# A change to a kernel

A Trainium2 kernel in raw Bass. Each change is traced through the code before it is run; then its result is given, and at the end why.

## The inputs

From the reference program:

~~~python
kernel_name = 'mk_macaron_d2_jaxref_r8_f7df9a'
~~~

The reference program's inputs, by name, type and shape:

~~~text
L0_attn_x: float32 [2, 1024, 256]
L0_attn_ln1_g: float32 [256]
L0_attn_ln1_b: float32 [256]
L0_attn_ln2_g: float32 [256]
L0_attn_ln2_b: float32 [256]
L0_attn_tm_decay: float32 [256]
L0_attn_tm_first: float32 [256]
L0_attn_tm_mk: float32 [1, 1, 256]
L0_attn_tm_mv: float32 [1, 1, 256]
L0_attn_tm_mr: float32 [1, 1, 256]
L0_attn_Wk: float32 [256, 256]
L0_attn_Wv: float32 [256, 256]
L0_attn_Wr: float32 [256, 256]
L0_attn_Wo: float32 [256, 256]
L0_attn_cm_mk: float32 [1, 1, 256]
L0_attn_cm_mr: float32 [1, 1, 256]
L0_attn_Wkey: float32 [1024, 256]
L0_attn_Wval: float32 [256, 1024]
L0_attn_Wcr: float32 [256, 256]
L0_ffn_gate_w: float32 [256, 8]
L0_ffn_w_gate: float32 [8, 256, 176]
L0_ffn_w_up: float32 [8, 256, 176]
L0_ffn_w_down: float32 [8, 176, 256]
L0_ffn_sw_gate: float32 [256, 352]
L0_ffn_sw_up: float32 [256, 352]
L0_ffn_sw_down: float32 [352, 256]
L1_attn_W_in: float32 [768, 256]
L1_attn_b_in: float32 [768]
L1_attn_W_out: float32 [256, 256]
L1_attn_b_out: float32 [256]
L1_ffn_gate_w: float32 [256, 32]
L1_ffn_wg: float32 [32, 256, 96]
L1_ffn_wu: float32 [32, 256, 96]
L1_ffn_wd: float32 [32, 96, 256]
L1_ffn_sg: float32 [256, 192]
L1_ffn_su: float32 [256, 192]
L1_ffn_sd: float32 [192, 256]
~~~

## The kernel

This version passes the check below. Parts that the changes do not touch are left out, as marked.

~~~python
import math
from contextlib import ExitStack
import concourse.bass as bass
from concourse import mybir
F32 = mybir.dt.float32
F32R = mybir.dt.float32r
I32 = mybir.dt.int32
ACT = mybir.ActivationFunctionType
ALU = mybir.AluOpType
AX = mybir.AxisListType
P = 128
D = 256
KD = D // P
BATCH, SEQ = 2, 1024
NTOK = BATCH * SEQ
BT = 512
NB = NTOK // BT
NT = BT // P
TT = NTOK // P
ST = SEQ // P
EPS = 1e-5
BIG = 16384.0
ROUND = 8388608.0
# ... lines 24 to 29 stand in the diff
        self.part = width // parts
        self.down_at = 2 * KD * width
        self.EW = self.down_at + parts * D
        self.TILES = (NTOK * top + experts * (P - 1)) // P
        self.PAIRS = -(-self.TILES // 2)
        self.ROWS = 2 * self.PAIRS * P
        self.NG = NT * top
        self.early = [min(self.PAIRS, (top * (t + 1) + experts) // 2) for t in range(TT)]
    def tiles_in(self, i):
        return min(2, self.TILES - 2 * i)
LY = [Layer(8, 2, 176, 2), Layer(32, 6, 96, 1)]
LAYER = [LY[0], LY[0], LY[1], LY[1]]
PAIR0 = [0, LY[0].PAIRS, 2 * LY[0].PAIRS, 2 * LY[0].PAIRS + LY[1].PAIRS]
GATHER0 = [0, NB * LY[0].NG, 2 * NB * LY[0].NG, 2 * NB * LY[0].NG + NB * LY[1].NG]
SH0, SH1 = 3, 2
CW0 = 3 * D
H1 = LY[1].H
# ... lines 47 to 52 left out
SETS = ["k1", "k1p", "k2", "q1", "q1p", "ss", "q2", "rn", "v1", "v2"]
WCOL = {"k1": 0, "k1p": 1, "k2": 2, "q1": 3, "q1p": 4, "q2": 5, "v1": 6, "v2": 7}
TAKEN = {"k1": 1, "k1p": 2, "q1": 3, "q1p": 4, "rn": 5, "v1": 6, "v2": 7}
class Chunk:
    def __init__(self, i, kind, f, b, c, n, bank, group, prods):
# ... lines 58 to 64 stand in the diff
        first = len(table)
        for c in range(n):
            if kind != "c":
                prods[0] += 1
            table.append(Chunk(len(table), kind, f, b, c, n, banks[c % len(banks)], group[0], prods[0]))
        runs[key] = (table[first:], group[0])
        group[0] += 1
    for b, banks in enumerate(((2, 2, 6), (2, 6, 2), (6, 2, 6), (2, 6, 2))):
        add(("s", 0, b), "s0", 0, b, SH0, banks)
    for b in range(NB):
        add(("c", b), "c", None, b, HID, (2, 3))
    for b, banks in enumerate(((2, 2, 2), (2, 6, 2), (6, 2, 6), (2, 6, 2))):
# ... lines 77 to 83 stand in the diff
def stage_chunks(s):
    return RUN["c", s - 2][0] if 2 <= s < 2 + NB else []
STAGES = 2 + NB
DRAIN = [ch for b in range(NB) for ch in RUN["s", 1, b][0]]
def program(nc, x_in, w0s, w0e, wsq, wa0, w1, wsh1, win, wout, gate0, gate1, vecs, rope, bcol, brow, ident_in, tri_in, cvec_in, xd, yd, out):
    place = [32 * -(-nc.sbuf_base // 32)]
    def sb(name, shape, dt, at=None):
        size = 4
        for n in shape[1:]:
            size *= n
        if at is None:
            at = place[0]
            place[0] += 32 * -(-size // 32)
        return nc.alloc_sbuf_tensor_at(name, shape, dt, offset=at)
    def area(at):
        upto = [at]
        def inside(name, shape, dt):
            n = 4 * math.prod(shape[1:])
            at = upto[0]
            upto[0] += 32 * -(-n // 32)
            return sb(name, shape, dt, at)
        return inside, upto
    with ExitStack() as ctx:
        def sem(name):
            return ctx.enter_context(nc.semaphore(name))
        ident = sb("ident", [P, P], F32)
# ... lines 110 to 126 left out
        eq = [sb(f"eq{i}", [P, NT, 32], F32) for i in range(2)]
        v8 = sb("v8", [P, TT, 8], F32)
        tot = sb("tot", [P, 2, TT], F32)
# ... lines 130 to 135 stand in the diff
        emap = sb("emap", [1, P], I32)
        wt = sb("wt", [P, TT, 8], F32)
        slot_of = sb("slot_of", [P, TT, 8], I32)
# ... lines 139 to 143 left out
        XT = sb("XT", [P, TT, D], F32)
        xnt = sb("xnt", [P, TT, D], F32)
        w_at = place[0]
# ... lines 147 to 149 left out
        r2_at = place[0]
        place[0] += 38912
        r1_at = place[0]
        W0E = sb("W0E", [P, LY[0].E, LY[0].EW], F32)
        tb_at = place[0]
        xd_in = sb("xd_in", [P, X_RING, 2, D], F32)
# ... lines 156 to 161 stand in the diff
        G = sb("G", [P, G_RING, D], F32)
        assert place[0] <= nc.sbuf_usable_end, (place[0], nc.sbuf_usable_end)
        stage = sb("stage", [P, 3, CW0], F32, tb_at)
        xt_at = tb_at + 4 * X_RING * 2 * D
        raw_wa = [sb("raw_wa0", [P, SQW], F32, tb_at + 4 * 3 * CW0)]
        assert tb_at + 4 * (3 * CW0 + SQW) <= s_at
        inside, upto = area(r2_at + NB * 4 * KD * BT * 2)
# ... lines 169 to 171 left out
        inside, upto = area(s_at)
        S0 = inside("S0", [P, 2, BT], F32)
        HL0 = inside("HL0", [P, 2, 2, BT], F32R)
        assert upto[0] <= tb_end
        SR = sb("SR", [P, 2, NT, D], F32, tb_at)
        inside, upto = area(r2_at)
        XA = inside("XA", [P, 2, NT, D], F32)
# ... lines 179 to 186 left out
        XH, XP = {}, {}
# ... lines 188 to 190 left out
        inside, upto = area(r1_at)
        OPC = [inside(f"OPC{i}", [P, 2, KD, BT], F32R) for i in range(2)]
        XH[1, 0] = inside("XH1_0", [P, 2, KD, BT], F32R)
        XH[1, 1] = inside("XH1_1", [P, 2, KD, BT], F32R)
        Hb.append(inside("Hb1", [P, KD, BT + 1], F32))
        assert upto[0] <= tb_at
        XH[1, 2] = sb("XH1_2", [P, 2, KD, BT], F32R, kw_at)
        XH[1, 3] = sb("XH1_3", [P, 2, KD, BT], F32R, r2_at)
        inside, upto = area(w_at)
        WE = inside("WE", [P, LY[1].E * LY[1].EW], F32)
        WS1 = inside("WS1", [P, SH1 * 2 * EWS], F32R)
        ring_at = upto[0]
# ... lines 203 to 205 left out
        inside, upto = area(r1_at)
# ... lines 207 to 214 left out
        assert upto[0] <= tb_at
        qt_at = upto[0]
        QT = inside("QT", [P, 2, KD, BT], F32)
        KB = inside("KB", [P, 2, KD, BT], F32)
        SQ = inside("SQ", [P, KD, BT], F32)
# ... lines 220 to 225 stand in the diff
        inside, upto = area(r1_at)
        S1 = inside("S1", [P, 2, BT], F32)
        HL1 = inside("HL1", [P, 2, 2, BT], F32R)
        stage1 = inside("stage1", [P, SH1, EWS], F32)
        early_ring = [inside(f"XHe{i}", [P, 2, KD, BT], F32R) for i in range(2)]
        for b in range(NB):
# ... lines 232 to 239 stand in the diff
        TX, TGU, THT, TY = 0, 1, 3, 7
        def twofold(f, q):
            return f >= 2
        def norm_bank(n):
            return A_BANK if n + 3 >= NB else B_BANK
        def freed(f, q):
            return max(q - 1, PAIR0[f]) if twofold(f, q) else q
        def up_bank(f, q):
            return A_BANK if twofold(f, q) and q % 2 else TGU
        def down_bank(f, q):
# ... lines 250 to 264 stand in the diff
                        [at(p, 4 * H1, D, H1) for p in range(2)])
            at = lambda part, a, n: WH[:, (2 * ch.c + part) * SQW + a:(2 * ch.c + part) * SQW + a + n]
            return ([[at(p, k * P, P) for p in range(2)] for k in range(KD)], None, [at(p, D, D) for p in range(2)])
# ... lines 268 to 273 left out
            return slice(b * NT, (b + 1) * NT)
        consts_in, consts_ready, raw_in = sem("consts_in"), sem("consts_ready"), sem("raw_in")
        x_landed = [sem(f"x_landed{b}") for b in range(NB)]
# ... lines 277 to 294 stand in the diff
                self.zed = sem("rt_zed")
                self.score = sem("rt_score")
                self.mask = sem("rt_mask")
                self.ranked = sem("rt_ranked")
                self.slots = sem("rt_slots")
                self.ecol = sem("rt_ecol")
                self.erow = sem("rt_erow")
                self.emap = sem("rt_emap")
                self.wt = sem("rt_wt")
        class ChunkSems:
            def __init__(self):
                self.gu = sem("ck_gu")
                self.silu = sem("ck_silu")
                self.prod = sem("ck_prod")
                self.hi = sem("ck_hi")
                self.lo = sem("ck_lo")
                self.down = sem("ck_down")
                self.sum = sem("ck_sum")
        class TileSems:
            def __init__(self):
                self.turned = sem("tl_turned")
                self.xT = sem("tl_xT")
                self.gu = sem("tl_gu")
                self.silu = sem("tl_silu")
# ... lines 319 to 324 stand in the diff
                self.sent = [sem(f"tl_sent{i}") for i in range(Y_RING)]
        class Mix0Sems:
            def __init__(self):
                self.aff1 = sem("a0_aff1")
                self.aff2 = sem("a0_aff2")
                self.dl1 = sem("a0_dl1")
                self.dl2 = sem("a0_dl2")
                self.mk = sem("a0_mk")
                self.mr = sem("a0_mr")
                self.mv = sem("a0_mv")
                self.pk = sem("a0_pk")
                self.pr = sem("a0_pr")
                self.pv = sem("a0_pv")
                self.po = sem("a0_po")
                self.kw = sem("a0_kw")
                self.sg = sem("a0_sg")
                self.narg = sem("a0_narg")
                self.ex = sem("a0_ex")
                self.wm = sem("a0_wm")
                self.xa = sem("a0_xa")
                self.ckm = sem("a0_ckm")
                self.crm = sem("a0_crm")
                self.psr = sem("a0_psr")
                self.sr = sem("a0_sr")
                self.xx = sem("a0_xx")
                self.edge = [sem("a0_edge1"), sem("a0_edge2")]
        class AttnSems:
            def __init__(self):
                self.made = sem("at_made")
                self.taken = sem("at_taken")
                self.krot = sem("at_krot")
                self.k2 = sem("at_k2")
                self.squares = sem("at_squares")
                self.std = sem("at_std")
                self.qrot = sem("at_qrot")
                self.q2 = sem("at_q2")
                self.wo = sem("at_wo")
                self.y = sem("at_y")
                self.add = sem("at_add")
                self.rn = sem("at_rn")
# ... lines 365 to 372 left out
        RT, CK, TL, A0, A1 = RouteSems(), ChunkSems(), TileSems(), Mix0Sems(), AttnSems()
# ... lines 374 to 378 left out
        def sent_upto(eng, n):
            for i in range(Y_RING):
                eng.wait_ge(TL.sent[i], 16 * len(range(i, n, Y_RING)))
# ... lines 382 to 385 left out
        def _(sp):
            for dst, src in ((ident, ident_in), (vec, vecs), (cvec, cvec_in)):
                sp.dma_start(dst[:], src).then_inc(consts_in, 16)
# ... lines 389 to 395 left out
            for i in range(SPLIT0):
                src, _, _, n = pieces[i]
                sp.dma_start(stage[:, i, 0:n], src).then_inc(raw_landed[i], 16)
            rows, left = NTOK, LY[0].ROWS
            while left:
                n = min(rows, left)
                sp.dma_start(xd[0][LY[0].ROWS - left:LY[0].ROWS - left + n], x_in[0:n]).then_inc(filled[0], 16)
# ... lines 403 to 407 left out
            def tiles(f, between=None):
                ly = LAYER[f]
                q0, q1 = PAIR0[f], PAIR0[f] + ly.PAIRS
# ... lines 411 to 466 left out
        def _(pool):
# ... lines 468 to 472 left out
            def shared_weights(i):
                _, dst, start, n = pieces[i]
# ... lines 475 to 499 left out
            def gather(f, t):
                ly = LAYER[f]
                sent_upto(pool, PAIR0[f] + ly.early[t])
                for m in range(t * ly.K, (t + 1) * ly.K):
                    _, k, n = gather_of(f, m)
# ... lines 505 to 519 left out
            for i in range(SPLIT0, SPLIT1):
                _, dst, start, n = pieces[i]
# ... lines 522 to 534 left out
            for s in range(1, STAGES):
# ... lines 536 to 545 left out
                if 0 <= b2 < NB:
# ... lines 547 to 552 left out
                    pool.wait_ge(T2_NORM.rows, NT * (b2 + 1))
# ... lines 554 to 585 left out
        def _(pe):
            mm = nc.tensor.matmul
            def turn(norm, b, src, bank):
                pe.wait_ge(norm.rows, NT * (b + 1))
# ... lines 590 to 593 left out
            def logits(f, b, bank):
                ly = LAYER[f]
                pe.wait_ge(F_NORM[f].lo, b + 1)
# ... lines 597 to 602 left out
            def rank(f, b, bank):
                E = LAYER[f].E
# ... lines 605 to 610 left out
                upto = ps[:, bank, NT * E:(2 * NT - 1) * E].rearrange("p (t e) -> p t e", t=NT - 1)
                mm(upto, ones, now[:, 1:NT, 0:E], start=True, stop=False)
                mm(ps[:, bank, NT * E:(2 * NT - 1) * E], ones, half((NT - 1) * E), start=False, stop=True)
                mm(ps[:, bank, (2 * NT - 1) * E:2 * NT * E], ones, nxt[:, 0, 0:E], start=True, stop=False)
# ... lines 615 to 620 stand in the diff
                    if ch.first:
                        pe.wait_ge(w_ready, SPLIT1)
                    pe.wait_ge(T2_NORM.lo, ch.b + 1)
                    x = OPC[ch.b % 2]
                else:
                    if ch.first:
                        pe.wait_ge(w_ready, SPLIT0 if ch.kind == "s0" else SPLIT2)
                    pe.wait_ge(F_NORM[ch.f].lo, ch.b + 1)
                    x = XH[ch.f, ch.b]
                for old in ahead:
                    if old.kind == "c":
                        pe.wait_ge(CK.silu, old.i + 1)
                    else:
                        pe.wait_ge(CK.prod, old.prods)
                gate, up, _ = halves(ch)
# ... lines 636 to 641 left out
                last.then_inc(CK.gu, 1)
            def down(ch):
                if ch.first:
                    pe.wait_ge(CK.sum, ch.group)
                    for h in range(2):
                        mm(ps[:, YB + h, :], one[64:P, 0:1].broadcast_to([64, P]), tri[64:P, 0:64].unsqueeze(1).broadcast_to([64, 8, 64]), start=True, stop=False)
                pe.wait_ge(CK.lo, ch.i + 1)
# ... lines 649 to 653 left out
                last.then_inc(CK.down, 1)
# ... lines 655 to 660 left out
            def shared(f, b):
                chunks = RUN["s", f, b][0]
                for i, ch in enumerate(chunks):
                    gate_up(ch, taken_over(ch))
                    if i >= 1:
# ... lines 666 to 676 stand in the diff
                ly = LAYER[f]
# ... lines 678 to 683 stand in the diff
                    for a in range(ly.tiles_in(q - q0)):
                        for k in range(KD):
                            last = nc.tensor.transpose(ps[:, TX, (2 * a + k) * P:(2 * a + k + 1) * P],
                                                       xd_in[:, q % X_RING, a, k * P:(k + 1) * P], ident[:, :])
                    last.then_inc(TL.turned, 1)
# ... lines 689 to 694 stand in the diff
                            last = nc.tensor.transpose(ps[0:ly.part, hth, n * P:(n + 1) * P],
                                                       hid[:, q % 2, a, c * ly.part:(c + 1) * ly.part], ident[:, :])
                    last.then_inc(TL.hturned, 1)
                def up(q):
                    i = q - q0
# ... lines 700 to 706 left out
                    pe.wait_ge(TL.xT, q + 1)
                    pe.wait_ge(TL.hid, freed(f, q))
                    bank = up_bank(f, q)
                    for a in range(ly.tiles_in(i)):
                        for k in range(KD):
                            dst = ps[:, bank + a, 0:2 * ly.H] if f < 2 else ps[:, bank, a * 2 * ly.H:(a + 1) * 2 * ly.H]
                            last = mm(dst, xT[:, q % 2, a, k, :], flat[:, bass.ds(expert[2 * q + a] + k * 2 * ly.H, 2 * ly.H)],
                                      start=(k == 0), stop=(k == KD - 1))
                    last.then_inc(TL.gu, 1)
                def down_rows(q):
# ... lines 717 to 722 stand in the diff
                                      flat[0:ly.part, bass.ds(expert[2 * q + a] + ly.down_at + c * D, D)],
                                      start=(c == 0), stop=(c == ly.parts - 1))
                    last.then_inc(TL.down, 1)
                pe.wait_ge(RT.emap, f + 1)
                turned(q0)
# ... lines 728 to 752 left out
            def first_prepare():
                chunks = [ch for b in range(NB) for ch in RUN["s", 0, b][0]]
                def turned(b):
                    if b:
                        pe.wait_ge(F_NORM[0].hi, b)
                    turn(F_NORM[0], b, xnt, B_BANK)
                def first_logits(b):
                    pe.wait_ge(F_NORM[0].hi, b + 1)
                    if b:
                        pe.wait_ge(RT.zed, b)
                    E = LY[0].E
# ... lines 764 to 772 left out
                def chunk(k):
                    if k == 2:
                        pe.wait_ge(F_NORM[0].hi, NB)
# ... lines 776 to 804 left out
            def route_logits(b):
                pe.wait_ge(F_NORM[2].hi, b + 1)
                E = LY[1].E
# ... lines 808 to 967 left out
            def project_out(s):
# ... lines 969 to 971 left out
                for h in range(ST // 2):
                    for i in range(2):
                        a = ((2 * h + i) % NT) * P
                        dst = ps[:, h, i * D:(i + 1) * D]
# ... lines 976 to 978 left out
            def logits_of(b):
                pe.wait_ge(F_NORM[3].hi, b + 1)
                E = LY[1].E
# ... lines 982 to 1053 left out
        def _(act):
            fn = nc.scalar.activation
# ... lines 1056 to 1058 left out
            def rows(norm, b, src):
                act.wait_ge(norm.scale, b + 1)
                for a in range(NT):
                    t = b * NT + a
                    fn(xnt[:, t, :], src[:, a, :], ACT.Identity, bias=rs[:, 2, t:t + 1], scale=rs[:, 1, t:t + 1]).then_inc(norm.rows, 1)
            def high(f, b, bank):
                act.wait_ge(F_NORM[f].turned, b + 1)
                fn(XH[f, b][:, 0], ps[:, bank:bank + 2, :], ACT.Copy).then_inc(F_NORM[f].hi, 1)
            def score(f, b, bank):
                E = LAYER[f].E
# ... lines 1069 to 1074 left out
            def silu(ch):
# ... lines 1076 to 1078 left out
                fn(S_of[ch.kind][0:ch.H, ch.i % 2, :], ps[0:ch.H, ch.bank, :], ACT.Silu).then_inc(CK.silu, 1)
            def hidden(ch):
                if ch.kind == "c":
                    act.wait_ge(CK.silu, ch.i + 1)
                else:
                    act.wait_ge(CK.prod, ch.prods)
                if ch.i >= 2:
                    act.wait_ge(CK.down, ch.i - 1)
                fn(HL_of[ch.kind][0:ch.H, 0, ch.i % 2, :], S_of[ch.kind][0:ch.H, ch.i % 2, :], ACT.Copy).then_inc(CK.hi, 1)
# ... lines 1088 to 1094 left out
            def first_prepare():
# ... lines 1096 to 1098 left out
                def plain(b):
                    act.wait_ge(F_NORM[0].turned, b + 1)
                    fn(XP[b][:, :, :], ps[:, B_BANK:B_BANK + 2, :], ACT.Copy).then_inc(F_NORM[0].hi, 1)
                def split_high(b):
                    act.wait_ge(F_NORM[0].hi, b + 1)
                    fn(XH[0, b][:, 0], XP[b][:, :, :], ACT.Copy).then_inc(x_split, 1)
# ... lines 1105 to 1133 left out
            def route_plain(b):
                act.wait_ge(F_NORM[2].turned, b + 1)
                fn(X2[b][:, :, :], ps[:, TURN2:TURN2 + 2, :], ACT.Copy).then_inc(F_NORM[2].hi, 1)
            def route_split(b):
                act.wait_ge(F_NORM[2].hi, b + 1)
                if b >= 2:
                    act.wait_ge(CK.gu, RUN["s", 2, b - 2][0][-1].i + 1)
                fn(XH[2, b][:, 0], X2[b][:, :, :], ACT.Copy).then_inc(x_split, 1)
# ... lines 1142 to 1149 left out
            def prepare2():
# ... lines 1151 to 1154 left out
                act.wait_ge(sh1_in, 16 * SH1)
                for c in range(SH1):
                    fn(WS1[:, 2 * c * EWS:(2 * c + 1) * EWS], stage1[:, c, :], ACT.Copy).then_inc(hi_split, 1)
# ... lines 1158 to 1163 left out
                score(2, 3, TURN2)
                shared(2, 1)
                route_split(2)
# ... lines 1167 to 1172 stand in the diff
                hth = THT if f < 2 else 2
                def turned(q):
                    act.wait_ge(TL.turned, q + 1)
                    if q >= 2:
                        act.wait_ge(TL.gu, q - 1)
                    m = ly.tiles_in(q - q0)
                    fn(xT[:, q % 2, 0:m].rearrange("p a k t -> p (a k t)"), ps[:, TX, 0:m * D], ACT.Copy).then_inc(TL.xT, 1)
                def hturned(q):
                    act.wait_ge(TL.hturned, q + 1)
# ... lines 1182 to 1188 stand in the diff
                        act.wait_ge(TL.hturned, q - 1)
                    m = ly.tiles_in(q - q0)
                    bank = up_bank(f, q)
                    if f < 2:
                        src = ps[:, bank:bank + m, 0:ly.H]
                    else:
                        src = ps[:, bank, 0:2 * m * ly.H].rearrange("p (a u h) -> p a u h", a=m, u=2)[:, :, 0, :]
                    fn(hid[:, q % 2, 0:m, 0:ly.H], src, ACT.Silu).then_inc(TL.silu, 1)
                turned(q0)
                for q in range(q0, q1):
                    if q + 1 < q1:
                        turned(q + 1)
                    if f < 2:
                        if q > q0:
                            hturned(q - 1)
                        if between:
                            between(q - q0)
                        gate(q)
                    else:
# ... lines 1208 to 1216 stand in the diff
                    act.wait_ge(A0.xx, b - 1)
                for a in range(first, end):
                    t = b * NT + a
                    fn(XA[:, b % 2, a, :], XT[:, t, :], ACT.Identity, bias=lead[:, 4, a:a + 1], scale=lead[:, 2, a:a + 1])
                    fn(xnt[:, t, :], XT[:, t, :], ACT.Identity, bias=lead[:, 5, a:a + 1], scale=lead[:, 3, a:a + 1]).then_inc(T1_NORM.rows, 1)
            def affine(norm, b, which, gain, shift, bank, free, done):
                if b:
                    act.wait_ge(free, b)
                if b % 2:
                    fn(Hb[which][:, :, 0:1], Hb[which][:, :, BT:BT + 1], ACT.Copy).then_inc(A0.edge[which], 1)
                else:
                    fn(Hb[which][:, :, 0:1], zeros[:, :].unsqueeze(2), ACT.Copy).then_inc(A0.edge[which], 1)
# ... lines 1229 to 1240 left out
            def powers(b1):
                act.wait_ge(A0.pr, b1 + 1)
                fn(SG[:, :, :], ps[:, A_BANK:A_BANK + 2, :], ACT.Tanh, scale=0.5).then_inc(A0.sg, 1)
                act.wait_ge(A0.narg, b1 + 1)
                fn(KW[:, :, :], Tm[:, :, :], ACT.Exp, scale=-1.0)
                fn(Tm[:, :, :], Tm[:, :, :], ACT.Exp).then_inc(A0.ex, 1)
# ... lines 1247 to 1256 left out
            def mixing():
                stream = []
                sent_upto(act, PAIR0[1])
                for s in range(1, STAGES):
# ... lines 1261 to 1263 left out
                    for j in range(max(8, len(chunks))):
# ... lines 1265 to 1272 left out
                        if j == 0 and 0 <= b2 - 1 < NB:
                            act.wait_ge(A0.psr, b2)
                            if b2 - 1 >= 2:
                                act.wait_ge(CK.sum, GROUP["c", b2 - 3] + 1)
# ... lines 1277 to 1290 left out
                        if j == 5 and t2:
                            act.wait_ge(A0.ckm, b2 + 1)
                            if b2 >= 2:
                                act.wait_ge(CK.gu, RUN["c", b2 - 2][0][-1].i + 1)
                            fn(OPC[b2 % 2][:, 0], M[2][:, :, :], ACT.Copy).then_inc(T2_NORM.hi, 1)
# ... lines 1296 to 1313 left out
            def flipped(b, bank):
                act.wait_ge(AT_NORM.turned, b + 1)
                if b >= 2:
                    A1.ready(act, b - 2, "v2")
                fn(XF[:, b % 2], ps[:, bank:bank + 2, :], ACT.Copy).then_inc(AT_NORM.hi, 1)
# ... lines 1319 to 1327 left out
            def keys(g):
# ... lines 1329 to 1333 left out
                fn(KB[:, g % 2, 1, :], ps[:, bank("k2"), :], ACT.Identity, bias=col("k2")).then_inc(A1.k2, 1)
                act.wait_ge(A1.k2, g + 1)
                act.wait_ge(A1.krot, g + 1)
                fn(SQ[:, :, :], KB[:, g % 2], ACT.Square).then_inc(A1.squares, 1)
# ... lines 1338 to 1342 left out
                fn(RN[:, :], ps[:, bank("ss"), 0:NT], ACT.Sqrt).then_inc(A1.std, 1)
                A1.ready(act, g, "q2")
                fn(QT[:, g % 2, 1, :], ps[:, bank("q2"), :], ACT.Identity, bias=col("q2")).then_inc(A1.q2, 1)
            def plain(b):
# ... lines 1347 to 1349 left out
                fn(X32[:, :, :], ps[:, B_BANK:B_BANK + 2, :], ACT.Copy).then_inc(F_NORM[3].hi, 1)
            def split_high(b):
                fn(XH[3, b][:, 0], ps[:, B_BANK:B_BANK + 2, :], ACT.Copy).then_inc(RT.zed, 1)
# ... lines 1353 to 1355 left out
            def window():
# ... lines 1357 to 1380 left out
                rows(F_NORM[3], 3, XT[:, tiles_of(3), :])
                score(3, 2, A_BANK + 1)
                plain(3)
                split_high(3)
# ... lines 1385 to 1390 stand in the diff
            tiles(0, lead_in)
            lead_out()
            mixing()
# ... lines 1394 to 1399 left out
        def _(dve):
            tt, ts, stt, copy = nc.vector.tensor_tensor, nc.vector.tensor_scalar, nc.vector.scalar_tensor_tensor, nc.vector.tensor_copy
            class Steps:
                def __init__(self):
                    self.n = 0
                def do(self, ins):
                    self.n += 1
                    ins.then_inc(dv, 1)
                def sync(self):
                    dve.wait_ge(dv, self.n)
# ... lines 1410 to 1419 left out
            def stats(norm, b, src):
                moments(b, src)
                ts(rs[:, 0, tiles_of(b)], mv[:, tiles_of(b), 1], EPS, None, ALU.add).then_inc(norm.var, 1)
            def offsets(norm, b, root=False):
# ... lines 1424 to 1427 left out
                stt(rs[:, 2, tiles_of(b)], mv[:, tiles_of(b), 0], -1.0, rs[:, 1, tiles_of(b)], ALU.mult, ALU.mult).then_inc(norm.scale, 1)
            def lead_stats(b):
                if b:
                    dve.wait_ge(T1_NORM.rows, NT * b)
# ... lines 1432 to 1438 left out
                ts(lead[:, 1, :], lead[:, 1, :], EPS, None, ALU.add).then_inc(T1_NORM.var, 1)
            def lead_offsets(b):
                dve.wait_ge(T1_NORM.inv, b + 1)
# ... lines 1442 to 1444 left out
                stt(lead[:, 5, :], mv[:, tiles_of(b), 0], -1.0, lead[:, 3, :], ALU.mult, ALU.mult).then_inc(T1_NORM.scale, 1)
            def low(f, b, bank):
                dve.wait_ge(F_NORM[f].hi, b + 1)
                tt(XH[f, b][:, 1], ps[:, bank:bank + 2, :], XH[f, b][:, 0].bitcast(F32), ALU.subtract).then_inc(F_NORM[f].lo, 1)
            def zed(f, b, bank):
                E = LAYER[f].E
# ... lines 1451 to 1454 left out
                tt(sc[:, tiles_of(b), 0:E], logit, smax[:, :].unsqueeze(2).broadcast_to([P, NT, E]), ALU.subtract).then_inc(RT.zed, 1)
            def chosen(f, b):
# ... lines 1457 to 1494 left out
                tt(nxt[:, 0, 0:E], f32(now[:, 0, 0:E]), couple[:, 1, 0:E], ALU.add).then_inc(RT.mask, 1)
            def slots(f, b, bank):
                ly = LAYER[f]
                E = ly.E
# ... lines 1499 to 1501 left out
                more, room, opened, upto = flat(eq[0]), flat(eq[1]), flat(pick), flat(rest)
# ... lines 1503 to 1547 left out
                ts(slot_of[:, tiles_of(b), :], v8[:, tiles_of(b), :], -1.0, BIG, ALU.mult, ALU.add).then_inc(RT.slots, 1)
# ... lines 1549 to 1552 left out
                if b == NB - 1:
# ... lines 1554 to 1559 left out
                    st.do(ts(whole, whole, -1.5 * ROUND, None, ALU.add))
                    st.sync()
                    st.do(stt(left, whole, -float(E), count, ALU.mult, ALU.add))
                    st.sync()
                    st.do(stt(left, count, float(n), left, ALU.is_lt, ALU.mult))
# ... lines 1565 to 1573 stand in the diff
                    weight_pair(f, b, k)
            def weight_pair(f, b, k):
                ly = LAYER[f]
                E, K = ly.E, ly.K
# ... lines 1578 to 1586 left out
                if k + 2 == K:
                    stt(wt[:, tiles_of(b), 0:K], wt[:, tiles_of(b), 0:K], 0.5, tot[:, 1, tiles_of(b)].unsqueeze(2).broadcast_to([P, NT, K]),
                        ALU.mult, ALU.mult).then_inc(RT.wt, 1)
            def prod(ch):
                if ch.kind == "c":
                    return
                dve.wait_ge(CK.silu, ch.i + 1)
                rows = S_of[ch.kind][0:ch.H, ch.i % 2, :]
                tt(rows, rows, ps[0:ch.H, ch.bank + 1, :], ALU.mult).then_inc(CK.prod, 1)
            def low_hidden(ch):
                dve.wait_ge(CK.hi, ch.i + 1)
                hl = HL_of[ch.kind]
                tt(hl[0:ch.H, 1, ch.i % 2, :], S_of[ch.kind][0:ch.H, ch.i % 2, :], hl[0:ch.H, 0, ch.i % 2, :].bitcast(F32), ALU.subtract).then_inc(CK.lo, 1)
            def finish(ch):
                rows = XT[:, tiles_of(ch.b), :].rearrange("p a d -> p (a d)")
                sums = ps[:, YB:YB + 2, :].rearrange("p a n -> p (a n)")
                dve.wait_ge(CK.down, ch.i + 1)
                if ch.kind == "c":
# ... lines 1605 to 1609 left out
                    stt(rows, gate, 0.5, rows, ALU.mult, ALU.add).then_inc(CK.sum, 1)
                else:
                    stt(rows, sums, 0.5, rows, ALU.mult, ALU.add).then_inc(CK.sum, 1)
# ... lines 1613 to 1620 left out
            def gathered(f, m):
                t, k, n = gather_of(f, m)
                if m % LAYER[f].NG == 0:
                    dve.wait_ge(RT.wt, NB * f + t // NT + 1)
                    dve.wait_ge(CK.sum, GROUP["s", f, t // NT] + 1)
# ... lines 1626 to 1628 left out
                stt(XT[:, t, :], G[:, n % G_RING, :], wt[:, t, k:k + 1], XT[:, t, :], ALU.mult, ALU.add).then_inc(g_used, 1)
# ... lines 1630 to 1632 left out
            def tiles(f, per_pair, after, beside=None, ahead=None, between=None):
                ly = LAYER[f]
                q0, q1 = PAIR0[f], PAIR0[f] + ly.PAIRS
                lag = 1 if f < 2 else 2
                done = [0]
                def gated(q):
                    dve.wait_ge(TL.silu, q + 1)
# ... lines 1640 to 1643 left out
                    else:
                        src = ps[:, bank, 0:2 * m * ly.H].rearrange("p (a u h) -> p a u h", a=m, u=2)[:, :, 1, :]
                    tt(hid[:, q % 2, 0:m, 0:ly.H], hid[:, q % 2, 0:m, 0:ly.H], src, ALU.mult).then_inc(TL.hid, 1)
                def rows(q):
                    dve.wait_ge(TL.down, q + 1)
                    if q >= Y_RING:
# ... lines 1650 to 1662 stand in the diff
                    rounds = ly.K // 2
                    if f >= 2 and 2 <= q - q0 < 2 + NB * rounds:
                        n = q - q0 - 2
                        weight_pair(f, n // rounds, 2 * (n % rounds))
                    for _ in range(per_pair):
                        m = done[0]
                        if m < NB * ly.NG and q - q0 >= ly.early[m // ly.K] + after:
                            gathered(f, m)
# ... lines 1671 to 1678 stand in the diff
                def first_stats(b):
                    dve.wait_ge(x_landed[b], 16)
                    stats(F_NORM[0], b, XT[:, tiles_of(b), :])
                def split_low(b):
                    dve.wait_ge(x_split, b + 1)
                    dve.wait_ge(RT.logits, b + 1)
                    tt(XH[0, b][:, 1], XP[b][:, :, :], XH[0, b][:, 0].bitcast(F32), ALU.subtract).then_inc(F_NORM[0].lo, 1)
# ... lines 1686 to 1728 left out
            def route_stats(b):
                dve.wait_ge(g_used, GATHER0[1] + (b + 1) * LY[0].NG)
# ... lines 1731 to 1733 left out
            def route_low(b):
                dve.wait_ge(x_split, NB + b + 1)
                tt(XH[2, b][:, 1], X2[b][:, :, :], XH[2, b][:, 0].bitcast(F32), ALU.subtract).then_inc(F_NORM[2].lo, 1)
# ... lines 1737 to 1747 left out
            def prepare2(first):
# ... lines 1749 to 1757 left out
                for c in range(SH1):
                    at = 2 * c * EWS
                    dve.wait_ge(hi_split, SPLIT1 + c + 1)
                    tt(WS1[:, at + EWS:at + 2 * EWS], stage1[:, c, :], WS1[:, at:at + EWS].bitcast(F32), ALU.subtract).then_inc(w_ready, 1)
# ... lines 1762 to 1801 left out
            def attended(b1):
                rows = XA[:, b1 % 2].rearrange("p a d -> p (a d)")
# ... lines 1804 to 1830 left out
            def mixing():
                stream, summed = [], []
                def finished(lag):
                    while len(summed) > lag:
                        ch = summed.pop(0)
                        if ch.last:
                            finish(ch)
# ... lines 1838 to 1888 left out
                for d, ch in enumerate(DRAIN):
# ... lines 1890 to 1896 left out
                    if d == 1:
                        dve.wait_ge(CK.sum, GROUP["c", NB - 1] + 1)
# ... lines 1899 to 1914 left out
            def residual(b):
                dve.wait_ge(AT_NORM.rows, NT * (b + 1))
# ... lines 1917 to 1919 left out
            def rotated(g, name, dst, done):
                bank = lambda n: (len(SETS) * (g % 2) + SETS.index(n)) % 4
                when = slice((g % 2) * BT, (g % 2 + 1) * BT)
                for part, table, tmp in ((name, COS, TA), (name + "p", SIN, TB)):
                    A1.ready(dve, g, part)
                    stt(tmp[:, :], ps[:, bank(part), :], BCOL[:, WCOL[part]:WCOL[part] + 1], table[:, when], ALU.add, ALU.mult).then_inc(A1.taken, 1)
                dve.wait_ge(A1.taken, len(TAKEN) * g + TAKEN[name + "p"])
                tt(dst, TA[:, :], TB[:, :], ALU.add).then_inc(done, 1)
                dve.wait_ge(done, g + 1)
            def key_sums(g):
# ... lines 1930 to 1936 left out
                tt(KB[:, g % 2], KB[:, g % 2], ps[:, bank, :].unsqueeze(1).broadcast_to([P, KD, BT]), ALU.mult).then_inc(A1.taken, 1)
# ... lines 1938 to 1950 left out
            def added(s, h):
                rows = XT[:, s * ST + 2 * h:s * ST + 2 * h + 2, :].rearrange("p t d -> p (t d)")
                dve.wait_ge(A1.y, 4 * s + h + 1)
                tt(rows, rows, ps[:, h, :], ALU.add).then_inc(A1.add, 1)
            def split_low(b):
                dve.wait_ge(RT.zed, NB * 2 + b + 1)
                tt(XH[3, b][:, 1], ps[:, B_BANK:B_BANK + 2, :], XH[3, b][:, 0].bitcast(F32), ALU.subtract).then_inc(F_NORM[3].lo, 1)
# ... lines 1958 to 1960 left out
            def first_turns(i):
                NG = LY[1].NG
                if i in (35, 47, 59):
                    b = (i - 35) // 12
                    dve.wait_ge(g_used, GATHER0[2] + (b + 1) * NG)
                    stats(AT_NORM, b, XT[:, tiles_of(b), :])
                if i in (39, 51, 63):
                    offsets(AT_NORM, (i - 39) // 12)
                if i == 53:
                    dve.wait_ge(att_in, 16 * 6)
# ... lines 1971 to 1976 stand in the diff
                m = [first]
                def gathers(n):
                    for _ in range(n):
# ... lines 1980 to 2027 left out
                for b in (2, 3):
                    split_low(b)
                    chosen(f, b)
# ... lines 2031 to 2037 stand in the diff
            nc.vector.memset(sc[:, :, 8:16], -1.0)
            nc.vector.memset(sc[:, :, 32:40], -1.0)
            nc.vector.memset(half_page[:, :].bitcast(F32), 63.5 / P)
# ... lines 2041 to 2052 left out
            copy(tri[:, :], val[:, 2:6, :].rearrange("p a e -> p (a e)")).then_inc(consts_ready, 1)
# ... lines 2054 to 2071 left out
def expert_table(gate, up, down, ly):
    import numpy as np
    E, H = ly.E, ly.H
    gu = np.concatenate([gate, up], axis=2).reshape(E, KD, P, 2 * H).transpose(0, 2, 1, 3).reshape(E, P, KD * 2 * H)
    d = padded(down.reshape(E, ly.parts, ly.part, D).transpose(0, 2, 1, 3).reshape(E, ly.part, ly.parts * D), 1, P)
    return np.concatenate([gu, d], axis=2)
def kernel(**inputs):
# ... lines 2079 to 2091 left out
    E1, EW1 = LY[1].E, LY[1].EW
# ... lines 2093 to 2128 left out
~~~

## The check

Each version is built for the chip and then run in the instruction-level simulator with its race detector on. The run must end, and the outputs must be finite and agree with the reference within bounds. A version can fail by a data race, a semaphore race, a deadlock, NaN or inf, wrong values, a read of memory that it has not written, or a refusal by the build. The simulator fills memory that was never written with NaN and refuses most reads of bytes that still belong to an earlier tile.

## Change 1, to the kernel above

~~~diff
--- before.py
+++ after.py
@@ -24,6 +24,8 @@
 FAR = 4194304.0
 X_RING, Y_RING, G_RING = 4, 3, 8
 LAG = 2
+PARTS0 = 0
+HALVED0 = 0
 class Layer:
     def __init__(self, experts, top, width, parts):
         self.E, self.K, self.H, self.parts = experts, top, width, parts
@@ -58,7 +60,7 @@
         self.i, self.kind, self.f, self.b, self.c, self.bank, self.group = i, kind, f, b, c, bank, group
         self.first, self.last = c == 0, c == n - 1
         self.prods = prods
-        self.H = H1 if kind == "s1" else P
+        self.H = H1 if kind in ("s1", "s3") else P
 def chunk_table():
     table, runs, group, prods = [], {}, [0], [0]
     def add(key, kind, f, b, n, banks):
@@ -77,7 +79,7 @@
         add(("s", 1, b), "s0", 1, b, SH0, banks)
     for f in (2, 3):
         for b in range(NB):
-            add(("s", f, b), "s1", f, b, SH1, (2,) if f == 2 else (2, 6))
+            add(("s", f, b), ("s1", "s3")[f - 2], f, b, SH1, (2,) if f == 2 else (2, 6))
     return table, runs
 CH, RUN = chunk_table()
 GROUP = {key: g for key, (_, g) in RUN.items()}
@@ -130,6 +132,7 @@
         smax = sb("smax", [P, NT], F32)
         need = sb("need", [P, (NT + 1) * 32], F32)
         last_of = sb("last_of", [P, (NT + 1) * 32], F32)
+        base_at = place[0]
         base = sb("base", [P, NT * 32], F32)
         pages = sb("pages", [P, 1], F32)
         ecol = sb("ecol", [P, 16], F32)
@@ -156,6 +159,7 @@
         xT = sb("xT", [P, 2, 2, KD, P], F32)
         s_at = place[0]
         hid = sb("hid", [P, 2, 2, LY[0].H], F32)
+        ht_at = place[0]
         hT = sb("hT", [P, 2, 4, P], F32)
         yo = sb("yo", [P, Y_RING, 2, D], F32)
         tb_end = place[0]
@@ -220,6 +224,7 @@
         TA = inside("TA", [P, BT], F32)
         TB = inside("TB", [P, BT], F32)
         RN = inside("RN", [P, NT], F32)
+        xh31_at = upto[0]
         XH[3, 1] = inside("XH3_1", [P, 2, KD, BT], F32R)
         assert upto[0] <= tb_end, (upto[0], tb_end)
         X32 = G[:, 0:4, :].rearrange("p (k a) d -> p k (a d)", k=KD)
@@ -232,8 +237,19 @@
             XH[2, b] = early_ring[b % 2]
         assert upto[0] <= tb_at
         XH[3, 0] = ring
-        XH[3, 2] = sb("XH3_2", [P, 2, KD, BT], F32R, qt_at - 2 * KD * BT * 4)
-        XH[3, 3] = sb("XH3_3", [P, 2, KD, BT], F32R, qt_at)
+        E1 = LY[1].E
+        inside, upto = area(ring_at)
+        WDH = inside("WDH", [P, E1, D], F32R)
+        XH[3, 2] = inside("XH3_2", [P, 2, KD, BT], F32R)
+        XH[3, 3] = inside("XH3_3", [P, 2, KD, BT], F32R)
+        S3 = inside("S3", [P, 2, BT], F32)
+        HL3 = inside("HL3", [P, 2, 2, BT], F32R)
+        assert upto[0] <= xh31_at
+        WDF = sb("WDF", [P, E1, LY[1].EW], F32R, w_at)
+        WDL = WDF[:, :, LY[1].down_at:]
+        WDR = WE[:, :].rearrange("p (e n) -> p e n", e=E1)[:, :, LY[1].down_at:]
+        hTp = sb("hTp", [P, 2, 2, 2, P], F32R, ht_at)
+        emap2 = sb("emap2", [1, P], I32, base_at)
         ps = ctx.enter_context(nc.psum_tensor("ps", [P, 8, BT], F32))
         YB, A_BANK, B_BANK = 0, 4, 6
         ROUTE, TURN2 = 4, 5
@@ -250,15 +266,15 @@
             if f < 2:
                 return TY
             return A_BANK + 1 if twofold(f, q) and q % 2 else 3
-        S_of = {"s0": S0, "c": S0, "s1": S1}
-        HL_of = {"s0": HL0, "c": HL0, "s1": HL1}
+        S_of = {"s0": S0, "c": S0, "s1": S1, "s3": S3}
+        HL_of = {"s0": HL0, "c": HL0, "s1": HL1, "s3": HL3}
         def halves(ch):
             if ch.kind == "s0":
                 at = lambda part, a, n: W0S[:, (2 * ch.c + part) * CW0 + a:(2 * ch.c + part) * CW0 + a + n]
                 return ([[at(p, k * P, P) for p in range(2)] for k in range(KD)],
                         [[at(p, D + k * P, P) for p in range(2)] for k in range(KD)],
                         [at(p, 2 * D, D) for p in range(2)])
-            if ch.kind == "s1":
+            if ch.kind in ("s1", "s3"):
                 at = lambda part, a, n, h=P: WS1[0:h, (2 * ch.c + part) * EWS + a:(2 * ch.c + part) * EWS + a + n]
                 return ([[at(p, k * H1, H1) for p in range(2)] for k in range(KD)],
                         [[at(p, (2 + k) * H1, H1) for p in range(2)] for k in range(KD)],
@@ -277,18 +293,22 @@
         raw_landed = [sem(f"raw_landed{i}") for i in range(SH0)]
         wa_in, x_split = sem("wa_in"), sem("x_split")
         hi_split, w_ready = sem("hi_split"), sem("w_ready")
+        ew_hi, ew_lo = sem("ew_hi"), sem("ew_lo")
         w0e_in, wsq_in, w1_in, sh1_in, att_in = sem("w0e_in"), sem("wsq_in"), sem("w1_in"), sem("sh1_in"), sem("att_in")
         filled = [sem("filled0"), sem("filled1")]
         scattered = [sem(f"scattered{f}") for f in range(4)]
         g_landed = [sem(f"g_landed{i}") for i in range(G_RING)]
         g_used, out_sent, dv = sem("g_used"), sem("out_sent"), sem("dv")
         class NormSems:
-            def __init__(self, name):
+            def __init__(self, name, parts=("hi", "lo")):
                 self.var, self.inv, self.scale = sem(name + "_var"), sem(name + "_inv"), sem(name + "_scale")
                 self.rows, self.turned = sem(name + "_rows"), sem(name + "_turned")
-                self.hi, self.lo = sem(name + "_hi"), sem(name + "_lo")
+                if "hi" in parts:
+                    self.hi = sem(name + "_hi")
+                if "lo" in parts:
+                    self.lo = sem(name + "_lo")
         F_NORM = [NormSems(f"nf{f}") for f in range(4)]
-        T1_NORM, T2_NORM, AT_NORM = NormSems("nt1"), NormSems("nt2"), NormSems("nat")
+        T1_NORM, T2_NORM, AT_NORM = NormSems("nt1", ()), NormSems("nt2"), NormSems("nat", ("hi",))
         class RouteSems:
             def __init__(self):
                 self.logits = sem("rt_logits")
@@ -319,6 +339,7 @@
                 self.hid = sem("tl_hid")
                 self.hturned = sem("tl_hturned")
                 self.hT = sem("tl_hT")
+                self.hlo = sem("tl_hlo")
                 self.down = sem("tl_down")
                 self.y = sem("tl_y")
                 self.landed = [sem(f"tl_landed{i}") for i in range(X_RING)]
@@ -615,6 +636,8 @@
                 mm(ps[:, bank, (2 * NT - 1) * E:2 * NT * E], ones, half(E), start=False, stop=True).then_inc(RT.ranked, 1)
             def expert_row(f, bank):
                 pe.wait_ge(RT.ecol, f + 1)
+                if f == 3:
+                    mm(ps[0:1, bank, P:2 * P], ecol[:, 14:15], ident[:, :], start=True, stop=True)
                 mm(ps[0:1, bank, 0:P], ecol[:, 13:14], ident[:, :], start=True, stop=True).then_inc(RT.erow, 1)
             def gate_up(ch, ahead):
                 if ch.kind == "c":
@@ -666,11 +689,16 @@
                         down(chunks[i - 1])
                 down(chunks[-1])
             regs = [[pe.alloc_register(f"expert{g}_{i}") for i in range(4)] for g in range(2)]
-            expert = {}
+            hi_regs = [[pe.alloc_register(f"high{g}_{i}") for i in range(4)] for g in range(2)]
+            expert, high_at = {}, {}
             def next_experts(f, q):
                 i = q - PAIR0[f]
                 g = (i // 2) % 2
                 pe.load(regs[g], emap[0:1, 2 * i:2 * i + 4])
+                if f == 3:
+                    pe.load(hi_regs[g], emap2[0:1, 2 * i:2 * i + 4])
+                    for r in range(4):
+                        high_at[2 * q + r] = pe.snap(hi_regs[g][r], min_val=0, max_val=(LAYER[f].E - 1) * D)
                 for r in range(4):
                     expert[2 * q + r] = pe.snap(regs[g][r], min_val=0, max_val=(LAYER[f].E - 1) * LAYER[f].EW)
             def tiles(f, beside=None, ahead=None, between=None):
@@ -678,6 +706,8 @@
                 q0, q1 = PAIR0[f], PAIR0[f] + ly.PAIRS
                 flat = W0E[:, :, :].rearrange("p e n -> p (e n)") if f < 2 else WE[:, :]
                 hth = THT if f < 2 else 2
+                whi = WDH[:, :, :].rearrange("p e n -> p (e n)")
+                wlo = WDF[:, :, :].rearrange("p e n -> p (e n)")
                 def turned(q):
                     pe.wait_ge(TL.landed[q % X_RING], 16 * (q // X_RING + 1))
                     pe.wait_ge(TL.xT, q)
@@ -689,6 +719,8 @@
                 def hturned(q):
                     pe.wait_ge(TL.hid, q + 1)
                     pe.wait_ge(TL.hT, q)
+                    if f == 3:
+                        pe.wait_ge(TL.hlo, HALVED0 + q - q0)
                     for a in range(ly.tiles_in(q - q0)):
                         for c in range(ly.parts):
                             n = a * ly.parts + c
@@ -717,6 +749,18 @@
                     pe.wait_ge(TL.hT, q + 1)
                     pe.wait_ge(TL.y, freed(f, q))
                     ty = down_bank(f, q)
+                    if f == 3:
+                        if q == q0:
+                            pe.wait_ge(ew_lo, PARTS0 + 4)
+                        pe.wait_ge(TL.hlo, HALVED0 + q - q0 + 1)
+                        for a in range(ly.tiles_in(q - q0)):
+                            dst, n = ps[:, ty, a * D:(a + 1) * D], ly.part
+                            hi = whi[0:n, bass.ds(high_at[2 * q + a], D)]
+                            mm(dst, hTp[0:n, q % 2, 0, a, :], hi, start=True, stop=False)
+                            mm(dst, hTp[0:n, q % 2, 0, a, :], wlo[0:n, bass.ds(expert[2 * q + a] + ly.down_at, D)], start=False, stop=False)
+                            last = mm(dst, hTp[0:n, q % 2, 1, a, :], hi, start=False, stop=True)
+                        last.then_inc(TL.down, 1)
+                        return
                     for a in range(ly.tiles_in(q - q0)):
                         for c in range(ly.parts):
                             last = mm(ps[:, ty, a * D:(a + 1) * D], hT[0:ly.part, q % 2, a * ly.parts + c, :],
@@ -1167,6 +1211,11 @@
                 shared(2, 2)
                 route_split(3)
                 shared(2, 3)
+            def down_high(g):
+                if g == 0:
+                    act.wait_ge(CK.gu, RUN["s", 3, 0][0][-1].i + 1)
+                    act.wait_ge(A1.add, 8)
+                fn(WDH[:, 8 * g:8 * g + 8, :], WDR[:, 8 * g:8 * g + 8, :], ACT.Copy).then_inc(ew_hi, 1)
             def tiles(f, beside=None, between=None):
                 ly = LAYER[f]
                 q0, q1 = PAIR0[f], PAIR0[f] + ly.PAIRS
@@ -1182,7 +1231,16 @@
                     if q >= 2:
                         act.wait_ge(TL.down, q - 1)
                     n_h = ly.tiles_in(q - q0) * ly.parts * P
+                    if f == 3:
+                        fn(hTp[0:ly.part, q % 2, 0].rearrange("p a t -> p (a t)")[:, 0:n_h], ps[0:ly.part, hth, 0:n_h], ACT.Copy).then_inc(TL.hT, 1)
+                        return
                     fn(hT[0:ly.part, q % 2].rearrange("p a t -> p (a t)")[:, 0:n_h], ps[0:ly.part, hth, 0:n_h], ACT.Copy).then_inc(TL.hT, 1)
+                def finished(q):
+                    act.wait_ge(TL.down, q + 1)
+                    if q >= Y_RING:
+                        act.wait_ge(TL.sent[q % Y_RING], 16 * (q // Y_RING))
+                    m = ly.tiles_in(q - q0)
+                    fn(yo[:, q % Y_RING, 0:m].rearrange("p a d -> p (a d)"), ps[:, down_bank(f, q), 0:m * D], ACT.Copy).then_inc(TL.y, 1)
                 def gate(q):
                     act.wait_ge(TL.gu, q + 1)
                     if q >= 2:
@@ -1208,9 +1266,14 @@
                         gate(q)
                         if q > q0:
                             hturned(q - 1)
+                        if f == 3 and q > q0 + 1:
+                            finished(q - 2)
                     if beside:
                         beside(q - q0)
                 hturned(q1 - 1)
+                if f == 3:
+                    finished(q1 - 2)
+                    finished(q1 - 1)
             def lead_rows(b, first=0, end=NT):
                 act.wait_ge(T1_NORM.scale, b + 1)
                 if b >= 2:
@@ -1385,6 +1448,7 @@
                 score(3, 3, A_BANK + 1)
                 for b in range(NB):
                     shared(3, b)
+                    down_high(b)
             act.wait_ge(consts_ready, 1)
             first_prepare()
             act.wait_ge(w_ready, SPLIT0 + 1)
@@ -1565,9 +1629,14 @@
                     st.sync()
                     st.do(nc.vector.tensor_reduce(ecol[:, 12:13], left, AX.X, ALU.add))
                     st.sync()
+                    if f == 3:
+                        st.do(ts(ecol[:, 14:15], ecol[:, 12:13], float(D), None, ALU.mult))
+                        st.sync()
                     ts(ecol[:, 13:14], ecol[:, 12:13], float(ly.EW), None, ALU.mult).then_inc(RT.ecol, 1)
             def experts(f, bank):
                 dve.wait_ge(RT.erow, f + 1)
+                if f == 3:
+                    copy(emap2[0:1, 0:2 * LAYER[f].PAIRS], ps[0:1, bank, P:P + 2 * LAYER[f].PAIRS])
                 copy(emap[0:1, 0:2 * LAYER[f].PAIRS], ps[0:1, bank, 0:2 * LAYER[f].PAIRS]).then_inc(RT.emap, 1)
             def weights(f, b):
                 for k in range(0, LAYER[f].K, 2):
@@ -1650,13 +1719,23 @@
                         dve.wait_ge(TL.sent[q % Y_RING], 16 * (q // Y_RING))
                     m = ly.tiles_in(q - q0)
                     copy(yo[:, q % Y_RING, 0:m].rearrange("p a d -> p (a d)"), ps[:, down_bank(f, q), 0:m * D]).then_inc(TL.y, 1)
+                def h_low3(q):
+                    dve.wait_ge(TL.hT, q + 1)
+                    if q >= 2:
+                        dve.wait_ge(TL.down, q - 1)
+                    n = ly.tiles_in(q - q0) * P
+                    part = lambda v: hTp[0:ly.part, q % 2, v].rearrange("p a t -> p (a t)")[:, 0:n]
+                    tt(part(1), ps[0:ly.part, 2, 0:n], part(0).bitcast(F32), ALU.subtract).then_inc(TL.hlo, 1)
                 for q in range(q0, q1):
                     if ahead:
                         ahead(q - q0)
                     gated(q)
                     if between:
                         between(q - q0)
-                    if q >= q0 + lag:
+                    if f == 3:
+                        if q > q0:
+                            h_low3(q - 1)
+                    elif q >= q0 + lag:
                         rows(q - lag)
                     if f < 2 and q - q0 < NB:
                         weights(f, q - q0)
@@ -1671,8 +1750,11 @@
                             done[0] += 1
                     if beside:
                         beside(q - q0)
-                for q in range(q1 - lag, q1):
-                    rows(q)
+                if f == 3:
+                    h_low3(q1 - 1)
+                else:
+                    for q in range(q1 - lag, q1):
+                        rows(q)
                 return done[0]
             def first_prepare():
                 chunks = [ch for b in range(NB) for ch in RUN["s", 0, b][0]]
@@ -1971,6 +2053,12 @@
                     residual(0)
                 if i == 57:
                     residual(1)
+            def down_low(g):
+                dve.wait_ge(ew_hi, PARTS0 + g + 1)
+                if g == 0:
+                    dve.wait_ge(TL.down, PAIR0[3])
+                rows = lambda v: v[:, 8 * g:8 * g + 8, :]
+                tt(rows(WDL), rows(WDR), rows(WDH).bitcast(F32), ALU.subtract).then_inc(ew_lo, 1)
             def window(first):
                 f = 3
                 NG = LY[1].NG
@@ -2031,7 +2119,9 @@
                     slots(f, b, A_BANK)
                 for b in range(NB):
                     shared(f, b)
-                experts(f, A_BANK)
+                    if b == NB - 1:
+                        experts(f, A_BANK)
+                    down_low(b)
             nc.vector.memset(minus_half[:, :], -0.5)
             nc.vector.memset(zeros[:, :], 0.0)
             nc.vector.memset(idle[:, :], 0.0)
~~~

### Trace

1. The hunks in order.
- Constants `PARTS0 = 0`, `HALVED0 = 0`.
- Kind `"s3"` for the f=3 shared chunks, width `H1`.
- `base_at`, `ht_at`, `xh31_at` record addresses.
- New layout from `ring_at`: `WDH`, `XH3_2`, `XH3_3`, `S3`, `HL3`. Aliases: `WDF` over `WE`, `hTp` over `hT`, `emap2` over `base`.
- `S_of`, `HL_of`, `halves` learn `"s3"`.
- Semaphores `ew_hi`, `ew_lo`, `tl_hlo` added; `nt1_hi`, `nt1_lo`, `nat_lo` dropped.
- PE: extra matmul in `expert_row(3)` into columns 128:256; `hi_regs` loaded from `emap2`; `hturned` waits on `TL.hlo`; three-matmul `down_rows` for f=3.
- ACT: `down_high`, `hturned` into `hTp`, `finished` takes over the `yo` copy for f=3.
- DVE: `ecol[:, 14:15]`, copy to `emap2`, `h_low3` replaces `rows` for f=3, `down_low`, `experts` moved ahead of `down_low(3)`.

2. Numbers for `LY[1]`. E=32, K=6, H=96, part=96, `down_at` = 2·2·96 = 384, EW = 640. TILES = (12288 + 4064)//128 = 127, PAIRS = 64, and the last pair has one tile. For `LY[0]`: (4096 + 1016)//128 = 39, PAIRS 20. PAIR0 = [0, 20, 40, 104], so f=3 runs q = 104..167.

3. Semaphore names. Three are added and three dropped, so the count is unchanged. The printed lines use `T1_NORM.var/inv/scale/rows`, `AT_NORM.hi`, and `T2_NORM.hi/lo`. All of these still exist.

4. Space. The new area is 32768 + 8192 + 8192 + 4096 + 8192 = 61440 bytes from `ring_at`, guarded by `assert upto[0] <= xh31_at`. The sizes between `w_at` and `r2_at` and before `qt_at` are in left-out lines, so the total cannot be formed. `hTp` is 2·2·2·128·4 = 4096 bytes, equal to `hT`'s 2·4·128·4. `emap2` is 512 bytes, equal to `base`'s NT·32·4. Column 14 lies within `ecol`'s 16 columns.

5. `WDH` starts at `ring_at`, and `XH[3, 0] = ring`. Does `down_high(0)` overwrite it while PE reads it? It waits `CK.gu` ≥ last chunk of `("s",3,0)` + 1, which is the last gate/up read of `XH[3,0]`. It also waits `A1.add` ≥ 8, the end of `added(1,3)`, which covers attention buffers beneath. Later g follow on the ACT queue behind those waits. What lies under `XH3_2`, `XH3_3`, `S3` and `HL3` at their first writes depends on sizes declared in left-out lines.

6. `down_low(g)` reads and writes the same bytes, as `WDR` and `WDL`, element for element. It waits `ew_hi` ≥ g+1, so ACT's read of that group of 8 experts is complete and `WDH` is written. For g=0 it waits `TL.down` ≥ 104, which closes PE's f=2 reads of the down columns. PE's f=3 `up` reads `expert + k·192` over 192 columns, ending at 384, which is disjoint from the written columns 384:640. PE's first f=3 read of the low halves waits `ew_lo` ≥ 4, after four increments. All 128 partitions are written, because `expert_table` pads the down part to P.

7. `TL.hlo` counts only f=3, one per pair.
- `h_low3(104)` waits `TL.hT` ≥ 105 and `TL.down` ≥ 103, then sets hlo = 1.
- `down_rows(104)` waits hlo ≥ 1 and hT ≥ 105.
- PE `hturned(105)` overwrites bank 2 only after hlo ≥ 1 and hT ≥ 105, so both readers are done.
- DVE reads bank 2 after ACT's read has completed, so there is no bank collision.
- q=167 has n = 128 on ACT, DVE and PE alike, and `down_rows(167)` waits 64, supplied by the trailing `h_low3(q1 - 1)`.
- Slot q%2 of `hTp` is reused after `TL.down` ≥ q−1 on both writers.
- The first writes over f=2's `hT` wait down ≥ 103 (q=104, slot 0, last read by 102) and ≥ 104 (slot 1).

8. `finished(q)` keeps both waits of the removed `rows(q)`, which were `TL.down` ≥ q+1 and `TL.sent`. At q=106 ACT issues `gate(106)`, `hturned(105)`, `finished(104)`. The loop covers 104..165 and the tail covers 166 and 167, so `TL.y` rises 64 times in order. `down_rows(106)` waits y ≥ `freed` = 105, given by `finished(104)`, which waits on `down_rows(104)` and on the send of q=101. The lag of 2 equals DVE's old `lag`, and `hturned(q-1)` precedes it, so no cycle appears. The PE loop order itself is left out. `yo` changes writer from DVE to ACT. For q=104 the wait is `sent[2]` ≥ 16·34, the send of q=101, which itself follows DVE's write.

9. PSUM flags in `down_rows`. Each `a` runs start, accumulate, stop on its own 256 columns before the next `a` starts. The Trainium skill, "PSUM — Partial Sum Buffer", states that a first matmul clears the bank's bits but not its data. Group a=0 is finished by then, so its sum stays. In `expert_row` both matmuls are single groups and the increment sits on the later one.

10. Index values. `ecol[:,14]` = expert·256, with maximum 31·256, matching `max_val`. `whi` is indexed by it over 8192 columns, and `wlo` by `expert + 384` over 256 columns. The sum hi·Whi + hi·Wlo + lo·Whi drops only lo·lo. `ecol[:,14]` is written, then `st.sync()` waits for its completion before the instruction that increments `RT.ecol`, so PE's read is ordered.

11. `emap2` carries no increment. The next DVE copy, to `emap`, increments `RT.emap`, and PE waits `RT.emap` ≥ 4 before loading. Does the later increment cover the earlier write? The PSUM page calls the VectorE queue strict FIFO. The Trainium skill, "VectorE: DVE Perf Modes", states that the next op does not start until the pipe empties, but warns that this is not a visibility fence for a same-engine read. Here the reader is PE, waiting on the completion of a later instruction that starts after the earlier one's pipe has emptied. This supports the order but is not a stated guarantee. PAIRS·2 = 128 columns are written and loads reach 2i+4 ≤ 128 for even i ≤ 62.

12. `emap2` overwrites `base` on partition 0. The last use of `base` is presumably in `slots(3,3)`, whose lines are left out. The printed chain runs from the `st.sync()` steps through `RT.ecol`, PE, and `RT.erow` ≥ 4, which the copy waits on. `slots` is not called after it.

13. `experts(3)` moved before `down_low(3)` but stays after `shared(3,3)`. It reads bank 4 columns 128:256, written by PE before `RT.erow`. `down_low(b)` waits on ACT's `down_high(b)`, which follows ACT's `shared(3,b)`. That in turn needs only DVE work issued before `down_low(b)`, so the waits resolve.

14. Legality. The F32R matmul operands `hTp`, `WDH` and `WDF` are written as F32R by ACT or DVE. Each DVE op has at most one PSUM input, and SBUF inputs start at partition 0. PE gains 8 registers; the Trainium skill does not say how many are available.

15. Weighing. No printed line gives a certain fault. The residual risks are the layout assertion and overlaps of steps 4 and 5, the register count, and the unsignalled `emap2` copy. The riskiest new access is the in-place rewrite of the down columns, closed by `dve.wait_ge(ew_hi, PARTS0 + g + 1)` and `pe.wait_ge(ew_lo, PARTS0 + 4)`. The forecast is a pass, with a data race the likeliest alternative.

Verdict before the run: it passes the check (chance of passing: 62 in 100).

### Result

The version passed the check. It also gave the right result on a Trainium2 chip.

## Why change 1 passed

A near version read memory that it had not written, or went out of bounds:

~~~text
RuntimeError: Attempt to read data for sbuf tensor WDF_164 (id: 121) accessed memory that's potentially conflicting with
  - WDL_162 (line 99, 
~~~

From that version to this one:

~~~diff
--- before.py
+++ after.py
@@ -246,8 +246,8 @@
         HL3 = inside("HL3", [P, 2, 2, BT], F32R)
         assert upto[0] <= xh31_at
-        WDL = sb("WDL", [P, E1, LY[1].EW], F32R, w_at)[:, :, LY[1].down_at:]
+        WDF = sb("WDF", [P, E1, LY[1].EW], F32R, w_at)
+        WDL = WDF[:, :, LY[1].down_at:]
         WDR = WE[:, :].rearrange("p (e n) -> p e n", e=E1)[:, :, LY[1].down_at:]
         hTp = sb("hTp", [P, 2, 2, 2, P], F32R, ht_at)
-        WDF = sb("WDF", [P, E1 * LY[1].EW], F32R, w_at)
         emap2 = sb("emap2", [1, P], I32, base_at)
         ps = ctx.enter_context(nc.psum_tensor("ps", [P, 8, BT], F32))
@@ -708,5 +708,5 @@
                 hth = THT if f < 2 else 2
                 whi = WDH[:, :, :].rearrange("p e n -> p (e n)")
-                wlo = WDF[:, :]
+                wlo = WDF[:, :, :].rearrange("p e n -> p (e n)")
                 def turned(q):
                     pe.wait_ge(TL.landed[q % X_RING], 16 * (q // X_RING + 1))
~~~

The riskiest place is the in-place rewrite of the down columns 384:640 of each expert. `down_low` writes the low halves over the bytes of `WE`, and the three-matmul form of `down_rows` for f=3 reads them back through `wlo` at `expert[2 * q + a] + ly.down_at`. The order is kept by `dve.wait_ge(ew_hi, PARTS0 + g + 1)` and `pe.wait_ge(ew_lo, PARTS0 + 4)`.

The rule that decides the case is the check's own: the simulator refuses most reads of bytes that still belong to an earlier tile, here `WDL`. The line that satisfies it is `WDL = WDF[:, :, LY[1].down_at:]`, with `wlo` a rearranged view of the same `WDF`, so writer and reader use one tensor. The 4 calls of `down_low`, 8 experts each, cover all 32 experts.

The near version declared `sb("WDL", ...)` and `sb("WDF", ...)` separately at `w_at`. VectorE wrote under `WDL`, nothing wrote under `WDF`, and `wlo = WDF[:, :]` was read by the matmul. The message names exactly that pair: a read of `WDF_164` conflicting with `WDL_162`. The printed difference touches no address and no wait, so the near version would likely read the same bytes on a chip (not run).

The f=3 gate/up matmuls still read `WE` columns 0:384, which `down_low` never writes.

The trace in hindsight. Step 11 overstates one point: the VectorE page adds that a next op that is not held starts earlier, and by that page's model nothing holds the `emap` copy, because both copies start in the same quadrant in PSUM and in SBUF. That copy therefore need not start after the pipe of the `emap2` copy has emptied. Step 6 found the in-place rewrite and the waits that order it. It did not test that the write through `WDL` and the read through `wlo` go under one tensor, `WDF`, which is the point on which the near version failed. Steps 4, 5, 8 and 12 rested on left-out lines. The pass settles the layout assertion, the overlaps from `ring_at`, the 8 added PE registers, and the race detector's acceptance of the `emap2` copy without an increment. The chip run gave the right result, which shows that order held in that run but does not make it a stated guarantee.

To carry over. When a change declares new SBUF tensors at an address already in use, check for each read that the same tensor, or a view of it, was the last to write those bytes. For most reads, correct waits alone do not satisfy the simulator if writer and reader are separate declarations over one address.
